# A change to a kernel

A Trainium2 kernel in raw Bass. Each change is traced through the code before it is run; then its result is given, and at the end why.

## The inputs

From the reference program:

~~~python
kernel_name = 'mk_xattn_seq_d4_seqx_r8_82c14f'
~~~

The reference program's inputs, by name, type and shape:

~~~text
x: float32 [32, 64, 128]
ctx_1024: float32 [32, 64, 128]
mask_BxSxS2_ik0: int32 [32, 64, 64]
mask_BxSxS2_if1: int32 [32, 64, 64]
mask_BxSxS_ik0: int32 [32, 64, 64]
mask_BxSxS2_ik1: int32 [32, 64, 64]
L0_xattn_sa_wq: float32 [128, 128]
L0_xattn_sa_bq: float32 [128]
L0_xattn_sa_wk: float32 [128, 128]
L0_xattn_sa_bk: float32 [128]
L0_xattn_sa_wv: float32 [128, 128]
L0_xattn_sa_bv: float32 [128]
L0_xattn_sa_wo: float32 [128, 128]
L0_xattn_sa_bo: float32 [128]
L0_xattn_ca_wq: float32 [128, 128]
L0_xattn_ca_bq: float32 [128]
L0_xattn_ca_wk: float32 [128, 128]
L0_xattn_ca_bk: float32 [128]
L0_xattn_ca_wv: float32 [128, 128]
L0_xattn_ca_bv: float32 [128]
L0_xattn_ca_wo: float32 [128, 128]
L0_xattn_ca_bo: float32 [128]
L0_xattn_ff_w1: float32 [128, 512]
L0_xattn_ff_b1: float32 [512]
L0_xattn_ff_w2: float32 [512, 128]
L0_xattn_ff_b2: float32 [128]
L0_xattn_ln1_g: float32 [128]
L0_xattn_ln1_b: float32 [128]
L0_xattn_ln2_g: float32 [128]
L0_xattn_ln2_b: float32 [128]
L0_xattn_ln3_g: float32 [128]
L0_xattn_ln3_b: float32 [128]
L1_xattn_norm1_w: float32 [128]
L1_xattn_norm2_w: float32 [128]
L1_xattn_norm3_w: float32 [128]
L1_xattn_sa_wq: float32 [128, 128]
L1_xattn_sa_wk: float32 [128, 128]
L1_xattn_sa_wv: float32 [128, 128]
L1_xattn_sa_wo: float32 [128, 128]
L1_xattn_ca_wq: float32 [128, 128]
L1_xattn_ca_wk: float32 [128, 128]
L1_xattn_ca_wv: float32 [128, 128]
L1_xattn_ca_wo: float32 [128, 128]
L1_xattn_gate_w: float32 [8, 128]
L1_xattn_exp_w1: float32 [8, 512, 128]
L1_xattn_exp_w2: float32 [8, 128, 512]
L1_xattn_sh_w1: float32 [512, 128]
L1_xattn_sh_w2: float32 [128, 512]
L2_xattn_Wq: float32 [128, 128]
L2_xattn_bq: float32 [128]
L2_xattn_Wk: float32 [128, 128]
L2_xattn_bk: float32 [128]
L2_xattn_Wv: float32 [128, 128]
L2_xattn_bv: float32 [128]
L2_xattn_Wo: float32 [128, 128]
L2_xattn_bo: float32 [128]
L2_xattn_ln_g: float32 [128]
L2_xattn_ln_b: float32 [128]
L3_xattn_W_q: float32 [128, 128]
L3_xattn_W_k: float32 [128, 128]
L3_xattn_W_v: float32 [128, 128]
L3_xattn_W_o: float32 [128, 128]
L3_xattn_w1: float32 [128, 128]
L3_xattn_b1: float32 [128]
L3_xattn_w2: float32 [128, 128]
L3_xattn_b2: float32 [128]
~~~

## The kernel

This version passes the check below. Parts that the changes do not touch are left out, as marked.

~~~python
from contextlib import ExitStack
import numpy as np
import concourse.bass as bass
from concourse import mybir
F32 = mybir.dt.float32
F32R = mybir.dt.float32r
BF16 = mybir.dt.bfloat16
I32 = mybir.dt.int32
U32 = mybir.dt.uint32
ACT = mybir.ActivationFunctionType
ALU = mybir.AluOpType
AX = mybir.AxisListType
B, S, D = 32, 64, 128
TOK = 2 * S
NP = B // 2
E, HID = 8, 512
HC = HID // 128
TILE = 512
NT = B * S // TILE
SUB = TILE // 128
NTOK = B * S
NB = (2 * NTOK + E * 127) // 128
JB = NB + 1
SPAN = (E * NTOK + E * 128) // (2 * NP)
WIDE = D + 2
NOWHERE = 1 << 20
LOOK = 8
EPS = 1e-5
NEG = -1e20
HEADS = [16, 16, 16, 16, 16, 8]
SELF = [True, False, True, False, False, False]
MASKED = [True, True, True, True, True, False]
POST = ["ln", "ln", "rms", "rms", "ln", "none"]
LN_BEFORE = [0, NP, 2 * NP, 2 * NP, 2 * NP, 3 * NP]
VECS = ["bq0", "bk0", "bq1", "bk1", "bq4", "bk4", "bv0", "bv1", "bv4",
        "g1", "b1", "g2", "b2", "n1", "n2", "n3", "gL2", "bL2", "ffb2", "l3b1", "l3b2"] + \
       [f"ffb1_{c}" for c in range(HC)]
VCOL = {name: n for n, name in enumerate(VECS)}
ROWS = ["g1", "b1", "g2", "b2", "g3", "b3", "gL2", "bL2", "bo0", "bo1", "bo4"]
ROW = {name: n for n, name in enumerate(ROWS)}
BIASED = {0: 0, 1: 1, 4: 2}
C_ID, C_J16, C_J8, C_IOTA, C_BASE = 0, 128, 132, 134, 142
C_STEP, C_UPTO, C_BLOCK = 150, 166, 230
C_O16 = C_BLOCK + JB
C_O8, C_END = C_O16 + 64, C_O16 + 96
OFF_PROJ, OFF_V, OFF_SCORE, OFF_PV, OFF_OUT, OFF_XT = 0, 1, 2, 3, 4, 5
OFF_F = 6
OFF_FY, OFF_FN, OFF_FB = 7, 8, 9
OFF_R1, OFF_R2, OFF_RP, OFF_RS = 6, 7, 8, 9
OFF_L3, OFF_ST = 7, 8
FF, RO, LAST = 1, 3, 5
STEADY = [6, 10, 10, NP, 8, 8]
LAST_OFF = OFF_FB
class Pair:
    def __init__(self, phase, i, half, parity):
        self.phase, self.i, self.p = phase, i, parity
        self.n = i + NP * phase
        self.half = half + NP // 2 * phase
def run_slots(eng, phases, slot, before=(), after=()):
    def fixed(s):
        def at(off):
            m = s - off
            if not 0 <= m < len(phases) * NP:
                return None
            i = m % NP
            return Pair(phases[m // NP], i, i // 2, i % 2)
        return at
    before, after = dict(before), dict(after)
    for part, phase in enumerate(phases):
        for s in range(STEADY[phase]):
            if part * NP + s in before:
                before[part * NP + s]()
            slot(fixed(part * NP + s))
            if part * NP + s in after:
                after[part * NP + s]()
        if STEADY[phase] == NP:
            continue
        with eng.Fori(STEADY[phase] // 2, NP // 2) as h:
            for u in range(2):
                def at(off, h=h, u=u):
                    return Pair(phase, 2 * h + (u - off), h + (u - off) // 2, (u - off) % 2)
                slot(at)
    for s in range(len(phases) * NP, len(phases) * NP + LAST_OFF):
        slot(fixed(s))
        if s in after:
            after[s]()
GROUPS = [[0, 1, 2, 3], [4, 5]]
def build(nc, a, out_t):
    ctx = ExitStack()
    with ctx:
        def sb(name, shape, dt=F32):
            return ctx.enter_context(nc.sbuf_tensor(name, shape, dt))
        def sem(name):
            return ctx.enter_context(nc.semaphore(name))
        cst = sb("cst", [128, C_END])
        before_in = sb("before_in", [128, 2, 128], BF16)
        idb = sb("idb", [128, 128], BF16)
        vec = sb("vec", [128, len(VECS)])
        rows = sb("rows", [128, len(ROWS), D])
        wat = sb("wat", [128, 6, 4, D])
        ffw1, ffw2 = sb("ffw1", [128, 1, HID]), sb("ffw2", [128, 1, HC, D])
        mow1, mow2 = sb("mow1", [128, 1 + E, HID]), sb("mow2", [128, 1 + E, HID])
        l3w1, l3w2 = sb("l3w1", [128, 1, D]), sb("l3w2", [128, 1, 1, D])
        gatew = sb("gatew", [128, 128])
        ident = cst[:, C_ID:C_ID + 128]
        iota, base = cst[:, C_IOTA:C_IOTA + E], cst[:, C_BASE:C_BASE + E]
        step128, block_no = cst[:, C_STEP:C_STEP + NP], cst[:, C_BLOCK:C_BLOCK + JB]
        upto = cst[:, C_UPTO:C_UPTO + E * E].rearrange("p (a b) -> p a b", a=E)
        x_tok = sb("x_tok", [128, NP, D])
        x_t = sb("x_t", [128, NP * TOK])
        row_bias = sb("row_bias", [128, 3, D])
        half_neg = sb("half_neg", [128, 1])
        zero_rows = sb("zero_rows", [32, SPAN // 32, WIDE])
        stage_x = sb("stage_x", [128, 2, TOK])
        stage_kv = sb("stage_kv", [128, 2, TOK])
        stage_m = sb("stage_m", [128, 2, 2 * S], I32)
        q_t, k_t = sb("q_t", [128, 2, TOK]), sb("k_t", [128, 2, TOK])
        k_by_j = sb("k_by_j", [128, 2, 4, TOK])
        prob = sb("prob", [128, 2, 16 * S])
        order_raw = prob[:, 1, 0:256].rearrange("p (a t) -> p a t", a=2)
        v_16 = sb("v_16", [128, 2, 2, 8, 32])
        v_8 = sb("v_8", [128, 2, 2, 4, 32])
        neg_m = sb("neg_m", [128, 2, 2, S], BF16)
        top = sb("top", [128, 2, 16])
        prob_t = sb("prob_t", [128, 2, 2, 512])
        inv = sb("inv", [128, 2, D])
        heads_t = sb("heads_t", [128, 2, TOK])
        y = sb("y", [128, 2, D])
        squares = sb("squares", [128, 2, D])
        stats = sb("stats", [128, 2, 6])
        moments = sb("moments", [128, 2, 2])
        spread = sb("spread", [128, 2, 1])
        rstd = sb("rstd", [128, 2, 1])
        normed = sb("normed", [128, 2, D])
        scaled = sb("scaled", [128, 2, D])
        token_rows = sb("token_rows", [128, NP, 2, WIDE])
        shared_h = sb("shared_h", [128, 2, HC, TILE])
        rows_in = sb("rows_in", [128, LOOK, WIDE])
        rows_t = sb("rows_t", [128, 2, D])
        hid = sb("hid", [128, 2, HID])
        hid_t = sb("hid_t", [128, 2, HID])
        rows_out = sb("rows_out", [128, LOOK, D])
        got = shared_h[:, :, :, :].rearrange("p a c t -> p (a c t)").rearrange("p (n i d) -> p n i d", i=NP, n=2)
        y2 = sb("y2", [128, 2, 2, D])
        sorted_rows = nc.dram_tensor("sorted_rows", [E * NTOK + E * 128, WIDE], F32).ap()
        expert_out = nc.dram_tensor("expert_out", [2 * NTOK, D], F32).ap()
        hid_f = sb("hid_f", [128, 2, HC, TOK])
        bv_cols = hid_f[:, 0, 0:3, :]
        sum_f = sb("sum_f", [128, 2, TOK])
        y_f = sb("y_f", [128, 2, D])
        stats_f = sb("stats_f", [128, 2, 6])
        mom_f = sb("mom_f", [128, 2, 2])
        spread_f, rstd_f = sb("spread_f", [128, 2, 1]), sb("rstd_f", [128, 2, 1])
        n_f, z_f, w_f = (sb(k, [128, 2, D]) for k in ("n_f", "z_f", "w_f"))
        meansq_f, rrms_f = sb("meansq_f", [128, 2, 1]), sb("rrms_f", [128, 2, 1])
        xn_f = sb("xn_f", [128, 2, D])
        hn_t = n_f
        logit = sb("logit", [128, 2, E])
        best = sb("best", [128, 2, 8])
        best_at = sb("best_at", [128, 2, 8], U32)
        best_f = sb("best_f", [128, 2, 8])
# ... lines 162 to 174 left out
        ps = ctx.enter_context(nc.psum_tensor("ps", [128, 8, 512], F32))
        B_PROJ, B_HEADS, B_OUT, B_F = 4, 5, 6, 7
        XT, FB, OUT, TURN = (slice(128 * n, 128 * n + 128) for n in range(4))
        B_SH, B_SY = (0, 1), (2, 3)
        B_XT, B_H, B_HT, B_Y = (0, 1), (2, 3), (4, 5), (6, 7)
        loaded = {k: sem(f"loaded_{k}") for k in ("small", "x_tok", "rows", "wat", "ff", "l3", "order", "mo")}
        set_zero, set_id, set_bv, set_order, set_mm, set_bias, set_rows = (
            sem(k) for k in ("set_zero", "set_id", "set_bv", "set_order", "set_mm", "set_bias", "set_rows"))
        ld_x = [sem(f"ld_x{p}") for p in range(2)]
        ld_kv = [sem(f"ld_kv{p}") for p in range(2)]
        ld_m = [sem(f"ld_m{p}") for p in range(2)]
        proj_d, vproj_d, score_d, pt0_d, pt1_d, pv_d, out_d, xt_d = (
            sem(k) for k in ("proj_d", "vproj_d", "score_d", "pt0_d", "pt1_d", "pv_d", "out_d", "xt_d"))
        q_e, k_e, v_e, exp_d, pt0_e, pt1_e, xt_e = (
            sem(k) for k in ("q_e", "k_e", "v_e", "exp_d", "pt0_e", "pt1_e", "xt_e"))
        top_d, sub_d, inv_d, heads_d, y_d, bns_d, agg_d, spread_d, norm_d = (
# ... lines 191 to 194 left out
        f_h, f_r, f_acc, f_o, f_turn, f_y, f_st, f_ag, f_sp, f_rs, f_nn, f_z, f_w, f_x, f_ms, f_rr, f_xn, f_back, f_xt = (
            sem(f"f_{k}") for k in ("h", "r", "acc", "o", "turn", "y", "st", "ag", "sp", "rs", "nn", "z", "w", "x",
                                    "ms", "rr", "xn", "back", "xt"))
# ... lines 198 to 203 left out
        s_h, s_act, s_acc, s_res = (sem(f"s_{k}") for k in ("h", "act", "acc", "res"))
# ... lines 205 to 209 left out
        c_1, c_y, c_t, c_xt, c_res = (sem(f"c_{k}") for k in ("1", "y", "t", "xt", "res"))
        stored = sem("stored")
        def v(name):
            return vec[:, VCOL[name]:VCOL[name] + 1]
        def heads(pair):
            return HEADS[pair.phase]
        def wait_apart(eng, sem_, value):
            eng.wait_ge(loaded["small"], 48)
            eng.wait_ge(sem_, value)
        def wait_pair(eng, sem_, pair, back=0, apart=False):
            if isinstance(pair.n, int) and pair.n - back < 0:
                return
            (wait_apart if apart else lambda e, *x: e.wait_ge(*x))(eng, sem_, pair.n + (1 - back))
        def wait_own(eng, sem_, pr, back=0, apart=False):
            if isinstance(pr.i, int) and pr.i - back < 0:
                return
            (wait_apart if apart else lambda e, *x: e.wait_ge(*x))(eng, sem_, pr.i + (1 - back))
        def own_ones(pair, k):
            at_ = C_O16 + 32 * k if heads(pair) == 16 else C_O8
            return cst[:, at_:at_ + 32]
        def row_buffer(pair):
            return token_rows[:, pair.i, 0, 0:D] if pair.phase == RO else normed[:, pair.p, :]
        load_at = {2 * NP + n: n for n in range(1 + E)}
        clears = 2 * NP
        def follows(at, off, phase):
            pr = at(off)
            return pr if pr is not None and pr.phase == phase else None
        block = ctx.enter_context(nc.Block())
        @block.sync
        def _(sp):
            sp.dma_start(wat[:, 0:1, :, :], a["wat"][:, 0:1, :, :]).then_inc(loaded["wat"], 16)
            sp.dma_start(vec[:, :], a["vec"]).then_inc(loaded["small"], 16)
            sp.dma_start(cst[:, :], a["cst"]).then_inc(loaded["small"], 16)
            sp.dma_start(order_raw, a["order"]).then_inc(loaded["order"], 16)
            sp.dma_start(gatew[:, :], a["gatew"]).then_inc(loaded["small"], 16)
            def load_ff():
                sp.dma_start(ffw1[:, :, :], a["ffw1"]).then_inc(loaded["ff"], 16)
                sp.dma_start(ffw2[:, :, :, :], a["ffw2"]).then_inc(loaded["ff"], 16)
            def load_expert(e):
                sp.dma_start(mow1[:, e, :], a["mow1"][:, e, :]).then_inc(loaded["mo"], 16)
                sp.dma_start(mow2[:, e, :], a["mow2"][:, e, :]).then_inc(loaded["mo"], 16)
            def load_last():
                sp.dma_start(l3w1[:, :, :], a["l3w1"]).then_inc(loaded["l3"], 16)
                sp.dma_start(l3w2[:, :, :, :], a["l3w2"]).then_inc(loaded["l3"], 16)
            masks = [a["m0"], a["m1"], a["m2"], a["m1"], a["m4"], None]
            def load(pr):
                ph, i, p = pr.phase, pr.i, pr.p
                if ph == FF + 1:
                    sp.wait_ge(f_xt, i + 1 if isinstance(i, int) else NP)
                elif ph == RO + 1:
                    sp.wait_ge(c_xt, i // 2 + 1 if isinstance(i, int) else NP // 2)
                wait_pair(sp, proj_d, pr, 2)
                if ph == 0:
                    tok = a["x_t"][bass.ds(i, 1), :, :].rearrange("a p t -> p (a t)")
                else:
                    tok = x_t[:, bass.ds(i * TOK, TOK)]
                sp.dma_start(stage_x[:, p, :], tok).then_inc(ld_x[p], 16)
                src = tok if SELF[ph] else a["ctx_t"][bass.ds(i, 1), :, :].rearrange("a p t -> p (a t)")
                wait_pair(sp, vproj_d, pr, 2)
                sp.dma_start(stage_kv[:, p, :], src).then_inc(ld_kv[p], 16)
                if MASKED[ph]:
                    wait_pair(sp, neg_d, pr, 2)
                    sp.dma_start(stage_m[:, p, :], masks[ph][bass.ds(i, 1), :, :].rearrange("a p t -> p (a t)"))\
                        .then_inc(ld_m[p], 16)
            def slot(at):
                pr = at(OFF_PROJ)
                if pr is not None:
                    load(pr)
                pr = follows(at, OFF_ST, LAST)
                if pr is not None:
                    wait_own(sp, l_y, pr)
                    cols = bass.ds(pr.i * TOK, TOK)
                    sp.dma_start(out_t[:, cols], x_t[:, cols]).then_inc(stored, 16)
            def load_rows(j):
                if j >= LOOK:
                    sp.wait_ge(st_rows[j % LOOK], 16 * (j // LOOK))
                row = sp.value_load(row_of[0:1, j:j + 1], min_val=0, max_val=E * NTOK + (E - 1) * 128)
                sp.dma_start(rows_in[:, j % LOOK, :], sorted_rows[bass.ds(row, 128), :]).then_inc(ld_rows[j % LOOK], 16)
            def blocks():
                sp.wait_ge(n_t, 1)
                sp.wait_ge(sent, 16 * 2 * NP)
                for j in range(NB):
                    load_rows(j)
            def fetch(k):
                if k == 0:
                    for q in range(LOOK):
                        sp.wait_ge(st_rows[q], 16 * len(range(q, NB, LOOK)))
                sp.dma_start(got[:, 0, 2 * k:2 * k + 2, :],
                             expert_out[256 * k:256 * k + 256, :].rearrange("(i p) d -> p i d", p=128)).then_inc(got_d[k], 16)
            run_slots(sp, GROUPS[0], slot,
                      {5: load_ff, NP: load_last, **{s: lambda e=e: load_expert(e) for s, e in load_at.items()}})
            blocks()
            for k in range(NP // 2):
                fetch(k)
            run_slots(sp, GROUPS[1], slot)
            sp.wait_ge(stored, 16 * NP)
        @block.gpsimd
        def _(pool):
            pool.memset(v_16[:, :, :, :, :], 0.0).then_inc(set_zero, 1)
            pool.memset(v_8[:, :, :, :, :], 0.0).then_inc(set_zero, 1)
            pool.memset(half_neg[:, :], -0.5).then_inc(set_zero, 1)
            pool.memset(zero_rows[:, :, 0:D], 0.0).then_inc(set_zero, 1)
            pool.memset(zero_rows[:, :, D:D + 1].bitcast(I32), NOWHERE).then_inc(set_zero, 1)
            pool.memset(zero_rows[:, :, D + 1:WIDE], 0.0).then_inc(set_zero, 1)
            pool.iota(token_rows[:, :, :, D:D + 1].rearrange("p i n d -> p i (n d)").bitcast(I32),
                      [[128, NP], [NTOK, 2]], base=0, channel_multiplier=1).then_inc(set_zero, 1)
            pool.memset(taken[:, 0, :], 0.0).then_inc(set_zero, 1)
            pool.wait_ge(set_zero, 8)
            pool.wait_ge(loaded["small"], 48)
            def slot(at):
                pr = follows(at, OFF_FN, FF)
                if pr is not None:
                    wait_own(pool, f_sp, pr)
                    wait_own(pool, f_nn, pr, 2)
                    pool.tensor_tensor(rstd_f[:, pr.p, :], spread_f[:, pr.p, :], half_neg[:, :], ALU.pow)\
                        .then_inc(f_rs, 1)
                pr = follows(at, OFF_FB, FF)
                if pr is not None:
                    wait_own(pool, f_ms, pr)
                    wait_own(pool, f_xn, pr, 2)
                    pool.tensor_tensor(rrms_f[:, pr.p, :], meansq_f[:, pr.p, :], half_neg[:, :], ALU.pow)\
                        .then_inc(f_rr, 1)
                pr = follows(at, OFF_FN, FF)
                if pr is not None:
                    p = pr.p
# ... lines 335 to 341 left out
                pr = at(OFF_XT)
                if pr is not None and POST[pr.phase] == "ln":
                    p = pr.p
                    g, b = {0: (rows[:, ROW["g1"], :], row_bias[:, 1, :]),
# ... lines 346 to 356 left out
                elif pr is not None and POST[pr.phase] == "rms":
                    wait_pair(pool, y_d, pr, 0, apart=True)
                    pool.tensor_copy(x_tok[:, pr.i, :], y[:, pr.p, :]).then_inc(res_d, 1)
                    if pr.phase == RO:
# ... lines 361 to 388 left out
                if pr is not None:
# ... lines 390 to 395 left out
                    for n in range(2):
                        pool.indirect_dma_start(sorted_rows, bass.IndirectOffsetOnAxis(place[:, i, n:n + 1], 0),
                                                token_rows[:, i, n, :], None).then_inc(sent, 16)
            def blocks():
                for j in range(NB):
                    pool.wait_ge(b_y, j + 1)
                    pool.indirect_dma_start(expert_out, bass.IndirectOffsetOnAxis(rows_in[:, j % LOOK, D:D + 1].bitcast(U32), 0),
                                            rows_out[:, j % LOOK, :], None, bounds_check=2 * NTOK - 1, oob_is_err=False)\
                        .then_inc(st_rows[j % LOOK], 16)
            def gathered(k):
                pool.wait_ge(c_y, k + 1)
                pool.tensor_tensor(x_tok[:, 2 * k:2 * k + 2, :], y2[:, k % 2, :, :],
                                   row_bias[:, 2:3, :].broadcast_to([128, 2, D]), ALU.add).then_inc(c_res, 1)
# ... lines 409 to 413 left out
        def _(pe):
            def bias_rows():
                pe.wait_ge(set_bv, 3)
                pe.wait_ge(loaded["wat"], 32)
                for ph, c in BIASED.items():
                    mm = pe.matmul(ps[:, B_OUT, c * D:(c + 1) * D], bv_cols[:, c, :], wat[:, ph, 3, :],
                                   start=True, stop=True)
                mm.then_inc(set_mm, 1)
            def bias_out():
                pe.wait_ge(set_bias, 1)
            pe.wait_ge(loaded["wat"], 16)
            pe.wait_ge(set_id, 1)
            def score_round(pr, r):
# ... lines 427 to 438 left out
            def slot(at):
# ... lines 440 to 460 left out
                if pr is not None:
                    p, npr = pr.p, heads(pr) // 2
                    wait_pair(pe, exp_d, pr)
                    for half, done in enumerate((pt0_d, pt1_d)):
# ... lines 465 to 469 left out
                        scored = at(OFF_SCORE)
                        if half == 0 and scored is not None:
                            score_round(scored, 1).then_inc(score_d, 1)
                pr = at(OFF_XT)
                if pr is not None:
                    wait_pair(pe, norm_d, pr)
                    if pr.phase == FF or pr.phase == FF + 1:
                        done = follows(at, OFF_FN, FF)
                        if done is not None:
                            wait_own(pe, f_y, done)
                    done = follows(at, OFF_FB, FF)
                    if done is not None:
                        wait_own(pe, f_xn, done)
                        pe.transpose(ps[:, B_OUT, FB], xn_f[:, done.p, :], ident).then_inc(f_back, 1)
                    pe.transpose(ps[:, B_OUT, XT], row_buffer(pr), ident).then_inc(xt_d, 1)
                pr = follows(at, OFF_RP, RO)
                if pr is not None:
                    wait_own(pe, r_c, pr)
                    if pr.i:
                        pe.wait_ge(r_t, pr.i)
                    else:
                        pe.wait_ge(set_order, 1)
                    wait_own(pe, r_k, pr, 1)
                    pe.wait_ge(r_lc, min(pr.i + 2, NP))
                    pe.matmul(ps[:, B_F, 256:256 + E], before_in[:, 0, :], chosen[:, pr.p, :], start=True, stop=False)
                    pe.matmul(ps[:, B_F, 256:256 + E], before_in[:, 1, :], taken[:, pr.i, :], start=False, stop=True)\
                        .then_inc(r_p, 1)
                pr = at(OFF_V)
                if pr is not None:
                    ph, p, dk = pr.phase, pr.p, D // heads(pr)
                    wait_pair(pe, k_e, pr)
                    wait_pair(pe, v_e, pr, 1)
                    wv = wat[:, ph, 2, :].rearrange("c (h par d) -> c par h d", par=2, d=dk)
                    for b in range(2):
                        for par in range(2):
                            mm = pe.matmul(ps[S * par:S * par + S, B_PROJ, 256 + 64 * b:320 + 64 * b]
                                           .rearrange("p (h d) -> p h d", d=dk),
                                           stage_kv[:, p, S * b:S * b + S], wv[:, par], start=True, stop=True,
                                           skip_group_check=True)
                    mm.then_inc(vproj_d, 1)
                pr = at(OFF_PROJ)
                if pr is not None:
                    ph, p = pr.phase, pr.p
                    pe.wait_ge(ld_x[p], 16 * (pr.half + 1))
                    pe.wait_ge(ld_kv[p], 16 * (pr.half + 1))
                    pe.matmul(ps[:, B_PROJ, 0:128], wat[:, ph, 0, :], stage_x[:, p, :], start=True, stop=True)
                    pe.matmul(ps[:, B_PROJ, 128:256], wat[:, ph, 1, :], stage_kv[:, p, :], start=True, stop=True)\
                        .then_inc(proj_d, 1)
                pr = at(OFF_SCORE)
                if pr is not None and at(OFF_PV) is None:
                    score_round(pr, 1).then_inc(score_d, 1)
                pr = at(OFF_OUT)
                if pr is not None:
                    wait_pair(pe, heads_d, pr)
                    before = at(OFF_XT)
                    if before is not None:
                        wait_pair(pe, xt_e, before)
                        before = follows(at, OFF_FB, FF)
                        if before is not None:
                            wait_own(pe, f_xt, before)
                    done = follows(at, OFF_FY, FF)
                    if done is not None:
                        wait_own(pe, f_o, done)
                        pe.transpose(ps[:, B_OUT, TURN], sum_f[:, done.p, :], ident).then_inc(f_turn, 1)
                    pe.matmul(ps[:, B_OUT, OUT], heads_t[:, pr.p, :], wat[:, pr.phase, 3, :], start=True, stop=True)\
                        .then_inc(out_d, 1)
                pr = follows(at, OFF_F, FF)
                if pr is not None:
                    x = x_t[:, bass.ds(pr.i * TOK, TOK)]
                    if isinstance(pr.i, int) and pr.i == 0:
                        pe.wait_ge(loaded["ff"], 32)
                    wait_own(pe, f_o, pr, 1)
                    wait_pair(pe, xt_e, pr)
                    for c in range(HC):
                        mm = pe.matmul(ps[:, B_F, c * 128:(c + 1) * 128], ffw1[:, 0, c * 128:(c + 1) * 128], x,
                                       start=True, stop=True)
                    mm.then_inc(f_h, 1)
                pr = follows(at, OFF_F, LAST)
                if pr is not None:
                    if isinstance(pr.i, int) and pr.i == 0:
                        pe.wait_ge(loaded["l3"], 32)
                    wait_own(pe, l_o, pr, 1)
                    wait_pair(pe, xt_e, pr)
                    pe.matmul(ps[:, B_F, 0:TOK], l3w1[:, 0, :], x_t[:, bass.ds(pr.i * TOK, TOK)], start=True, stop=True)\
                        .then_inc(l_h, 1)
                pr = follows(at, OFF_R1, RO)
                if pr is not None:
                    wait_own(pe, r_k, pr, OFF_RP - OFF_R1)
                    wait_own(pe, r_lc, pr, 1)
                    wait_own(pe, r_x, pr)
                    pe.matmul(ps[:, B_F, 128:128 + E], hn_t[:, pr.p, :], gatew[:, 0:E], start=True, stop=True)\
                        .then_inc(r_l, 1)
                pr = at(OFF_V)
# ... lines 563 to 574 left out
                if pr is not None:
# ... lines 576 to 582 left out
                    for b in range(2):
                        for k in range(step):
                            for g in range(4):
                                q = g * step + k
                                half, c = divmod(q, npr // 2)
                                mm = pe.matmul(ps[32 * g:32 * g + 32, B_HEADS, S * b:S * b + S],
                                               vb[:, p, b, q, :],
                                               prob_t[:, p, half, c * 128 + S * b:c * 128 + S * b + S],
                                               start=k == 0, stop=k == step - 1, skip_group_check=True)
                    for k in range(step):
                        for g in range(4):
                            half, c = divmod(g * step + k, npr // 2)
                            mm = pe.matmul(ps[32 * g:32 * g + 32, B_HEADS, 128:128 + TOK], own_ones(pr, k),
                                           prob_t[:, p, half, c * 128:c * 128 + TOK],
                                           start=k == 0, stop=k == step - 1, skip_group_check=True)
                    mm.then_inc(pv_d, 1)
            def count_all():
                pe.wait_ge(r_t, NP)
                pe.wait_ge(r_k, NP)
                pe.matmul(ps[:, B_F, 256:256 + E], before_in[:, 1, :], taken[:, NP, :], start=True, stop=True).then_inc(n_c, 1)
            def shared_in(t):
                if t == 0:
                    pe.wait_ge(loaded["mo"], 16 * 2 * (1 + E))
                    pe.wait_ge(pt1_e, NP * (RO + 1))
                pe.wait_ge(xt_e, NP * RO + SUB * (t + 1))
                for c in range(HC):
                    k = HC * t + c
                    if k >= 2:
                        pe.wait_ge(s_act, k - 1)
                    pe.matmul(ps[:, B_SH[k % 2], :], mow1[:, 0, c * 128:(c + 1) * 128], x_t[:, t * TILE:(t + 1) * TILE],
                              start=True, stop=True).then_inc(s_h, 1)
            def shared_out(t):
                pe.wait_ge(s_act, HC * (t + 1))
                if t >= 2:
                    pe.wait_ge(s_res, t - 1)
                for u in range(SUB):
                    for c in range(HC):
                        mm = pe.matmul(ps[:, B_SY[t % 2], u * 128:(u + 1) * 128], shared_h[:, t % 2, c, u * 128:(u + 1) * 128],
                                       mow2[:, 0, c * 128:(c + 1) * 128], start=c == 0, stop=c == HC - 1)
                mm.then_inc(s_acc, 1)
            def blocks():
                pe.wait_ge(n_t, 1)
                pe.wait_ge(s_act, HC * NT)
                pe.wait_ge(s_res, NT)
                expert = {}
                for s in range(NB + 3):
                    j = s
                    if j < NB:
                        expert[j] = pe.value_load(weight_of[0:1, j:j + 1], min_val=1, max_val=E)
                        pe.wait_ge(ld_rows[j % LOOK], 16 * (j // LOOK + 1))
                        if j >= 2:
                            pe.wait_ge(b_xs, j - 1)
                        pe.transpose(ps[:, B_XT[j % 2], 0:128], rows_in[:, j % LOOK, 0:D], ident).then_inc(b_xt, 1)
                    j = s - 1
                    if 0 <= j < NB:
                        pe.wait_ge(b_xs, j + 1)
                        if j >= 2:
                            pe.wait_ge(b_act, j - 1)
                        pe.matmul(ps[:, B_H[j % 2], :], rows_t[:, j % 2, :],
                                  mow1[:, bass.ds(expert[j], 1), :].rearrange("k e h -> k (e h)"), start=True, stop=True)\
                            .then_inc(b_h, 1)
                    j = s - 3
                    if j >= 0:
                        pe.wait_ge(b_te, j + 1)
                        if j >= 2:
                            pe.wait_ge(b_y, j - 1)
                        e = expert.pop(j)
                        for c in range(HC):
                            mm = pe.matmul(ps[:, B_Y[j % 2], 0:D], hid_t[:, j % 2, c * 128:(c + 1) * 128],
                                           mow2[:, bass.ds(e, 1), c * 128:(c + 1) * 128].rearrange("k e d -> k (e d)"),
                                           start=c == 0, stop=c == HC - 1)
                        mm.then_inc(b_acc, 1)
                    j = s - 2
                    if 0 <= j < NB:
                        pe.wait_ge(b_act, j + 1)
                        if j >= 2:
                            pe.wait_ge(b_te, j - 1)
                        for c in range(HC):
                            mm = pe.transpose(ps[:, B_HT[j % 2], c * 128:(c + 1) * 128], hid[:, j % 2, c * 128:(c + 1) * 128], ident)
                        mm.then_inc(b_t, 1)
            def back(k):
                pe.wait_ge(c_y, k + 1)
                if k:
                    pe.wait_ge(c_xt, k)
                for u in range(2):
                    mm = pe.transpose(ps[:, B_F, u * 128:(u + 1) * 128], y2[:, k % 2, u, :], ident)
                mm.then_inc(c_t, 1)
            drain = len(GROUPS[0]) * NP
            run_slots(pe, GROUPS[0], slot, {3: bias_rows, 4: bias_out},
                      {drain + 5: lambda: shared_in(0), drain + 6: lambda: shared_in(1), drain + 7: lambda: shared_out(0),
                       drain + 8: count_all})
            shared_in(2)
            shared_out(1)
            shared_in(3)
            shared_out(2)
            shared_out(3)
            blocks()
            back(0)
            run_slots(pe, GROUPS[1], slot, {s: lambda s=s: back(s) for s in range(1, NP // 2)})
        @block.scalar
        def _(act):
            act.wait_ge(loaded["small"], 48)
            act.dma_start(wat[:, 1:6, :, :], a["wat"][:, 1:6, :, :]).then_inc(loaded["wat"], 16)
            act.dma_start(rows[:, :, :], a["rows"].partition_broadcast(128)).then_inc(loaded["rows"], 16)
            act.dma_start(x_tok[:, :, :], a["x_tok"].rearrange("i p d -> p i d")).then_inc(loaded["x_tok"], 16)
            act.wait_ge(set_zero, 2)
            biases = {0: ("bq0", "bk0"), 1: ("bq1", "bk1"), 4: ("bq4", "bk4")}
            def clear(pr):
                if isinstance(pr.i, int) and pr.i == 0 and pr.phase == 0:
                    act.wait_ge(set_zero, 6)
                n = pr.i * SPAN if pr.phase == 0 else pr.i * SPAN + NP * SPAN
                act.dma_start(sorted_rows[bass.ds(n, SPAN), :].rearrange("(p k) d -> p k d", p=32), zero_rows[:, :, :])\
                    .then_inc(set_rows, 16)
            def slot(at):
                pr = at(OFF_PROJ)
                if pr is not None and pr.phase < 2:
                    clear(pr)
                pr = follows(at, OFF_FY, FF)
                if pr is not None:
                    wait_own(act, f_acc, pr)
# ... lines 703 to 720 left out
                if pr is not None:
# ... lines 722 to 724 left out
                    if ph == RO:
                        wait_own(act, r_l, pr, 2)
                        act.activation(hn_t[:, pr.p, :], src, ACT.Copy, scale=v("n3")).then_inc(r_x, 1)
                    if POST[ph] == "ln":
                        g, b = {0: ("g1", "b1"), 1: ("g2", "b2"), 4: ("gL2", "bL2")}[ph]
                        act.activation(dst, src, ACT.Identity, bias=v(b), scale=v(g)).then_inc(xt_e, 1)
                    elif POST[ph] == "rms":
                        act.activation(dst, src, ACT.Copy, scale=v({2: "n2", 3: "n3"}[ph])).then_inc(xt_e, 1)
                    else:
                        act.activation(dst, src, ACT.Copy).then_inc(xt_e, 1)
                pr = follows(at, OFF_FB, FF)
                if pr is not None:
                    wait_own(act, f_back, pr)
                    act.activation(x_t[:, bass.ds(pr.i * TOK, TOK)], ps[:, B_OUT, FB], ACT.Copy, scale=v("n1"))\
                        .then_inc(f_xt, 1)
                pr = at(OFF_PROJ)
                if pr is not None:
                    p = pr.p
                    wait_pair(act, proj_d, pr)
                    wait_pair(act, score_d, pr, 2)
                    for n, (dst, done) in enumerate(((q_t, q_e), (k_t, k_e))):
                        src = ps[:, B_PROJ, 128 * n:128 * n + 128]
                        if pr.phase in biases:
                            act.activation(dst[:, p, :], src, ACT.Identity, bias=v(biases[pr.phase][n])).then_inc(done, 1)
                        else:
                            act.activation(dst[:, p, :], src, ACT.Copy).then_inc(done, 1)
                pr = follows(at, OFF_F, FF)
                if pr is not None:
# ... lines 753 to 795 left out
                if pr is not None and POST[pr.phase] != "ln":
# ... lines 797 to 802 left out
                    else:
                        act.wait_ge(res_d, LAST * NP - 1 if isinstance(pr.i, int) and pr.i == 0 else LAST * NP)
                        wait_pair(act, y_d, pr)
                        act.activation(normed[:, p, :], y[:, p, :], ACT.Copy).then_inc(norm_d, 1)
            def shared(t):
                if t >= 2:
                    act.wait_ge(s_acc, t - 1)
                for c in range(HC):
                    k = HC * t + c
                    act.wait_ge(s_h, k + 1)
                    act.activation(shared_h[:, t % 2, c, :], ps[:, B_SH[k % 2], :], ACT.Silu).then_inc(s_act, 1)
            def blocks():
                for s in range(NB + 1):
                    j = s
                    if j < NB:
                        act.wait_ge(b_xt, j + 1)
                        if j >= 2:
                            act.wait_ge(b_h, j - 1)
                        act.activation(rows_t[:, j % 2, :], ps[:, B_XT[j % 2], 0:128], ACT.Copy, scale=v("n3")).then_inc(b_xs, 1)
                    j = s - 1
                    if j >= 0:
                        act.wait_ge(b_h, j + 1)
                        if j >= 2:
                            act.wait_ge(b_t, j - 1)
                        act.activation(hid[:, j % 2, :], ps[:, B_H[j % 2], :], ACT.Silu).then_inc(b_act, 1)
            def fetch(k):
                if k == 0:
                    for q in range(LOOK):
                        act.wait_ge(st_rows[q], 16 * len(range(q, NB, LOOK)))
                act.dma_start(got[:, 1, 2 * k:2 * k + 2, :],
                             expert_out[NTOK + 256 * k:NTOK + 256 * k + 256, :].rearrange("(i p) d -> p i d", p=128)).then_inc(got_d[k], 16)
            def back(k):
                act.wait_ge(c_t, k + 1)
                act.activation(x_t[:, 2 * k * TOK:(2 * k + 2) * TOK], ps[:, B_F, 0:2 * TOK], ACT.Copy).then_inc(c_xt, 1)
            drain = len(GROUPS[0]) * NP
            run_slots(act, GROUPS[0], slot, after={drain + 5: lambda: shared(0), drain + 6: lambda: shared(1)})
# ... lines 839 to 846 left out
        def _(dve):
# ... lines 848 to 854 left out
            def residuals():
                dve.wait_ge(set_mm, 1)
                dve.wait_ge(loaded["rows"], 16)
                bo = rows[:, ROW["bo0"]:ROW["bo0"] + 3, :]
                dve.tensor_tensor(row_bias[:, :, :], ps[:, B_OUT, 0:3 * D].rearrange("p (c d) -> p c d", c=3), bo, ALU.add)\
                    .then_inc(set_bias, 1)
                dve.wait_ge(set_bias, 1)
                dve.tensor_tensor(row_bias[:, 1, :], row_bias[:, 1, :], rows[:, ROW["b1"], :], ALU.add).then_inc(set_bias, 1)
                dve.wait_ge(loaded["x_tok"], 16)
                dve.tensor_tensor(x_tok[:, :, :], x_tok[:, :, :], row_bias[:, 0:1, :].broadcast_to([128, NP, D]), ALU.add)\
                    .then_inc(set_bias, 1)
                dve.wait_ge(set_bias, 3)
            def slot(at):
# ... lines 868 to 906 left out
                if pr is not None and MASKED[pr.phase]:
                    p = pr.p
                    dve.wait_ge(ld_m[p], 16 * (pr.half + 1))
                    wait_pair(dve, mask_d, pr, 2)
                    dve.tensor_scalar(neg_m[:, p, :, :], stage_m[:, p, :].rearrange("p (a k) -> p a k", a=2), 0, None, ALU.is_equal)\
# ... lines 912 to 949 left out
                if one is not None:
                    wait_own(dve, r_lc, one, apart=True)
                    dve.max(best[:, p, :], logit[:, p, :]).then_inc(r_mx, 1)
                if two is not None:
# ... lines 954 to 961 left out
                if one is not None:
                    wait_own(dve, r_mx, one, apart=True)
                    dve.max_index(best_at[:, p, :], best[:, p, :], logit[:, p, :]).then_inc(r_ix, 1)
                    dve.tensor_tensor(gap[:, p, :], best[:, p, 1:2], best[:, p, 0:1], ALU.subtract).then_inc(r_gap, 1)
                pr = at(OFF_OUT)
                if pr is not None:
# ... lines 968 to 970 left out
                    if ph > 0:
                        if ph == FF + 1:
                            wait_own(dve, f_x, pr)
                        elif ph == RO + 1:
                            dve.wait_ge(c_res, pr.i // 2 + 1 if isinstance(pr.i, int) else NP // 2)
                        else:
                            dve.wait_ge(res_d, RES_BEFORE[ph - 1] + 1 + pr.i)
# ... lines 978 to 981 left out
                if pr is not None:
                    p, ph = pr.p, pr.phase
                    if POST[ph] == "ln":
                        wait_pair(dve, y_d, pr)
                        dve.bn_stats(stats[:, p, :], y[:, p, :]).then_inc(bns_d, 1)
                        wait_pair(dve, bns_d, pr, apart=True)
                        dve.bn_aggr(moments[:, p, :], stats[:, p, :]).then_inc(agg_d, 1)
                        wait_pair(dve, agg_d, pr)
# ... lines 990 to 995 left out
                if pr is not None:
# ... lines 997 to 1002 left out
                    dve.bn_stats(stats_f[:, p, :], y_f[:, p, :]).then_inc(f_st, 1)
                    wait_own(dve, f_st, pr, apart=True)
                    dve.bn_aggr(mom_f[:, p, :], stats_f[:, p, :]).then_inc(f_ag, 1)
                    wait_own(dve, f_ag, pr)
# ... lines 1007 to 1018 left out
            def shared(t):
                dve.wait_ge(s_acc, t + 1)
                dve.wait_ge(res_d, RES_BEFORE[RO] + SUB * (t + 1))
                dve.tensor_tensor(x_tok[:, SUB * t:SUB * t + SUB, :], ps[:, B_SY[t % 2], :].rearrange("p (s d) -> p s d", s=SUB),
                                  x_tok[:, SUB * t:SUB * t + SUB, :], ALU.add).then_inc(s_res, 1)
            def after_own(step):
                dve.wait_ge(loaded["small"], 48)
                dve.wait_ge(n_d, step)
            def block_table():
                wide = [128, JB, E]
                dve.wait_ge(n_c, 1)
                dve.tensor_copy(count[:, :], ps[:, B_F, 256:256 + E]).then_inc(n_d, 1)
                after_own(1)
                dve.tensor_tensor(fills[:, :, :], count[:, :].unsqueeze(2).broadcast_to([128, E, NP]),
                                  step128.unsqueeze(1).broadcast_to([128, E, NP]), ALU.is_gt).then_inc(n_d, 1)
                after_own(2)
                dve.tensor_reduce(n_blocks[:, :], fills[:, :, :], AX.X, ALU.add).then_inc(n_d, 1)
                after_own(3)
                dve.tensor_tensor(sums[:, :, :], n_blocks[:, :].unsqueeze(1).broadcast_to([128, E, E]), upto, ALU.mult)\
                    .then_inc(n_d, 1)
                after_own(4)
                dve.tensor_reduce(end[:, :], sums[:, :, :], AX.X, ALU.add).then_inc(n_d, 1)
                after_own(5)
                dve.tensor_tensor(past[:, :, :], end[:, :].unsqueeze(1).broadcast_to(wide),
                                  block_no.unsqueeze(2).broadcast_to(wide), ALU.is_le).then_inc(n_d, 1)
                after_own(6)
                dve.tensor_reduce(own[:, :], past[:, :, :], AX.X, ALU.add).then_inc(n_d, 1)
                dve.tensor_tensor(past_n[:, :, :], past[:, :, :], n_blocks[:, :].unsqueeze(1).broadcast_to(wide), ALU.mult)\
                    .then_inc(n_d, 1)
                after_own(8)
                dve.tensor_scalar(own_f[:, :], own[:, :], float(E - 1), 1.0, ALU.min, ALU.add).then_inc(n_d, 1)
                dve.tensor_reduce(start[:, :], past_n[:, :, :], AX.X, ALU.add).then_inc(n_d, 1)
                after_own(10)
                dve.tensor_copy(weight_of[:, :], own_f[:, :]).then_inc(n_d, 1)
                dve.tensor_tensor(start[:, :], block_no, start[:, :], ALU.subtract).then_inc(n_d, 1)
                after_own(12)
                dve.tensor_scalar(start[:, :], start[:, :], 128.0, None, ALU.mult).then_inc(n_d, 1)
                after_own(13)
                dve.tensor_scalar(row_f[:, :], own[:, :], float(NTOK), None, ALU.mult).then_inc(n_d, 1)
                after_own(14)
                dve.tensor_tensor(row_f[:, :], row_f[:, :], start[:, :], ALU.add).then_inc(n_d, 1)
                after_own(15)
                dve.tensor_copy(row_of[:, :], row_f[:, :]).then_inc(n_t, 1)
            def blocks():
                for s in range(NB + 1):
                    j = s - 1
                    if j >= 0:
                        dve.wait_ge(b_acc, j + 1)
                        if j >= LOOK:
                            dve.wait_ge(st_rows[j % LOOK], 16 * (j // LOOK))
                        dve.tensor_scalar(rows_out[:, j % LOOK, :], ps[:, B_Y[j % 2], 0:D], rows_in[:, j % LOOK, D + 1:WIDE], None,
                                          ALU.mult).then_inc(b_y, 1)
                    j = s
                    if j < NB:
                        dve.wait_ge(b_t, j + 1)
                        if j >= 2:
                            dve.wait_ge(b_acc, j - 1)
                        dve.tensor_copy(hid_t[:, j % 2, :], ps[:, B_HT[j % 2], :]).then_inc(b_te, 1)
            def combine(k):
                pairs = slice(2 * k, 2 * k + 2)
                dve.wait_ge(got_d[k], 32)
                if k == 0:
                    dve.wait_ge(s_res, NT)
                if k >= 2:
                    dve.wait_ge(c_t, k - 1)
                    dve.wait_ge(c_res, k - 1)
                dve.tensor_tensor(x_tok[:, pairs, :], got[:, 0, pairs, :], x_tok[:, pairs, :], ALU.add).then_inc(c_1, 1)
                dve.wait_ge(c_1, k + 1)
                dve.tensor_tensor(y2[:, k % 2, :, :], got[:, 1, pairs, :], x_tok[:, pairs, :], ALU.add).then_inc(c_y, 1)
            drain = len(GROUPS[0]) * NP
            run_slots(dve, GROUPS[0], slot, {4: residuals}, {drain + 7: lambda: shared(0)})
            block_table()
            shared(1)
            shared(2)
            shared(3)
            blocks()
            dve.sem_inc(bns_d, 2 * NP)
            dve.sem_inc(agg_d, 2 * NP)
            combine(0)
            run_slots(dve, GROUPS[1], slot, {s: lambda s=s: combine(s) for s in range(1, NP // 2)})
RES_BEFORE = [NP * sum(k != "none" for k in POST[:n]) for n in range(len(POST))]
def constants():
    r = np.arange(128)
    cst = np.zeros((128, C_END), np.float32)
    cst[:, C_ID:C_ID + 128] = np.eye(128)
    cst[:, C_J16:C_J16 + 4] = r[:, None] % 32 // 8 == np.arange(4)
    cst[:, C_J8:C_J8 + 2] = r[:, None] % 32 // 16 == np.arange(2)
    cst[:, C_IOTA:C_IOTA + E] = np.arange(E)
    par, col = r[:, None] // S, np.arange(32)
    for k in range(2):
        cst[:, C_O16 + 32 * k:C_O16 + 32 * k + 32] = col // 8 == 2 * k + par
    cst[:, C_O8:C_O8 + 32] = col // 16 == par
    cst[:, C_BASE:C_BASE + E] = NTOK * np.arange(E)
    cst[:, C_STEP:C_STEP + NP] = 128 * np.arange(NP)
# ... lines 1113 to 1116 left out
def both_ways(mask):
    m = mask.reshape(NP, 2, S, S)
    return np.stack([m, m[:, ::-1]], axis=3).reshape(NP, TOK, 2 * S)
def kernel(**inputs):
# ... lines 1121 to 1124 left out
    cst, order = constants()
    wat = np.stack([
        np.stack([L0["sa_wq"], L0["sa_wk"], L0["sa_wv"], L0["sa_wo"]]),
        np.stack([L0["ca_wq"], L0["ca_wk"], L0["ca_wv"], L0["ca_wo"]]),
# ... lines 1129 to 1168 left out
    for name, arr in arrays.items():
        arr = np.ascontiguousarray(arr)
        feed[f"in_{name}"] = arr
        aps[name] = nc.dram_tensor(f"in_{name}", arr.shape, mybir.dt.from_np(arr.dtype), kind="ExternalInput").ap()
    out_t = nc.dram_tensor("out_t", [D, NP * TOK], F32, kind="ExternalOutput").ap()
# ... lines 1174 to 1177 left out
~~~

## The check

Each version is built for the chip and then run in the instruction-level simulator with its race detector on. The run must end, and the outputs must be finite and agree with the reference within bounds. A version can fail by a data race, a semaphore race, a deadlock, NaN or inf, wrong values, a read of memory that it has not written, or a refusal by the build. The simulator fills memory that was never written with NaN and refuses most reads of bytes that still belong to an earlier tile. The race detector takes semaphore waits and drains, with what follows from them, as order. Queue order serves between TensorE's matmuls and transposes, except in the row-tile case below; on another engine it does not order a compute instruction's write after an earlier compute instruction's read, whatever the distance. It also counts as data races, when nothing orders them, two engines on one PSUM bank and 32-partition quadrant, reads included; two matmuls from different row tiles of one tiling mode into one bank and quadrant; and two Pool instructions in which different Q7 cores both read or both write the same 16 partitions, the cores being counted from each operand's start partition. A wait on an engine's compute instruction covers its earlier compute instructions. Most reads of SBUF or PSUM bytes last written under another tensor's name are refused, padding included.

## Change 1, to the kernel above

~~~diff
--- before.py
+++ after.py
@@ -111,7 +111,6 @@
         row_bias = sb("row_bias", [128, 3, D])
         half_neg = sb("half_neg", [128, 1])
         zero_rows = sb("zero_rows", [32, SPAN // 32, WIDE])
-        stage_x = sb("stage_x", [128, 2, TOK])
         stage_kv = sb("stage_kv", [128, 2, TOK])
         stage_m = sb("stage_m", [128, 2, 2 * S], I32)
         q_t, k_t = sb("q_t", [128, 2, TOK]), sb("k_t", [128, 2, TOK])
@@ -140,7 +139,7 @@
         hid = sb("hid", [128, 2, HID])
         hid_t = sb("hid_t", [128, 2, HID])
         rows_out = sb("rows_out", [128, LOOK, D])
-        got = shared_h[:, :, :, :].rearrange("p a c t -> p (a c t)").rearrange("p (n i d) -> p n i d", i=NP, n=2)
+        got = mow1[:, 1:1 + E, :].rearrange("p e h -> p (e h)").rearrange("p (n i d) -> p n i d", i=NP, n=2)
         y2 = sb("y2", [128, 2, 2, D])
         sorted_rows = nc.dram_tensor("sorted_rows", [E * NTOK + E * 128, WIDE], F32).ap()
         expert_out = nc.dram_tensor("expert_out", [2 * NTOK, D], F32).ap()
@@ -254,17 +253,17 @@
             masks = [a["m0"], a["m1"], a["m2"], a["m1"], a["m4"], None]
             def load(pr):
                 ph, i, p = pr.phase, pr.i, pr.p
-                if ph == FF + 1:
-                    sp.wait_ge(f_xt, i + 1 if isinstance(i, int) else NP)
-                elif ph == RO + 1:
-                    sp.wait_ge(c_xt, i // 2 + 1 if isinstance(i, int) else NP // 2)
-                wait_pair(sp, proj_d, pr, 2)
+                kept = x_t[:, bass.ds(i * TOK, TOK)]
                 if ph == 0:
-                    tok = a["x_t"][bass.ds(i, 1), :, :].rearrange("a p t -> p (a t)")
+                    src = a["x_t"][bass.ds(i, 1), :, :].rearrange("a p t -> p (a t)")
+                    wait_pair(sp, proj_d, pr, 2)
+                    sp.dma_start(kept, src).then_inc(ld_x[p], 16)
+                elif SELF[ph]:
+                    if ph == FF + 1:
+                        sp.wait_ge(f_xt, i + 1 if isinstance(i, int) else NP)
+                    src = kept
                 else:
-                    tok = x_t[:, bass.ds(i * TOK, TOK)]
-                sp.dma_start(stage_x[:, p, :], tok).then_inc(ld_x[p], 16)
-                src = tok if SELF[ph] else a["ctx_t"][bass.ds(i, 1), :, :].rearrange("a p t -> p (a t)")
+                    src = a["ctx_t"][bass.ds(i, 1), :, :].rearrange("a p t -> p (a t)")
                 wait_pair(sp, vproj_d, pr, 2)
                 sp.dma_start(stage_kv[:, p, :], src).then_inc(ld_kv[p], 16)
                 if MASKED[ph]:
@@ -273,7 +272,7 @@
                         .then_inc(ld_m[p], 16)
             def slot(at):
                 pr = at(OFF_PROJ)
-                if pr is not None:
+                if pr is not None and not (pr.phase == RO + 1 and isinstance(pr.i, int) and pr.i < 2):
                     load(pr)
                 pr = follows(at, OFF_ST, LAST)
                 if pr is not None:
@@ -299,6 +298,8 @@
             run_slots(sp, GROUPS[0], slot,
                       {5: load_ff, NP: load_last, **{s: lambda e=e: load_expert(e) for s, e in load_at.items()}})
             blocks()
+            for i in range(2):
+                load(Pair(RO + 1, i, 0, i))
             for k in range(NP // 2):
                 fetch(k)
             run_slots(sp, GROUPS[1], slot)
@@ -510,9 +511,16 @@
                 pr = at(OFF_PROJ)
                 if pr is not None:
                     ph, p = pr.phase, pr.p
-                    pe.wait_ge(ld_x[p], 16 * (pr.half + 1))
+                    if ph == 0:
+                        pe.wait_ge(ld_x[p], 16 * (pr.half + 1))
+                    elif ph == FF + 1:
+                        wait_own(pe, f_xt, pr)
+                    elif ph == RO + 1:
+                        pe.wait_ge(c_xt, pr.i // 2 + 1 if isinstance(pr.i, int) else NP // 2)
+                    else:
+                        wait_pair(pe, xt_e, pr, NP)
                     pe.wait_ge(ld_kv[p], 16 * (pr.half + 1))
-                    pe.matmul(ps[:, B_PROJ, 0:128], wat[:, ph, 0, :], stage_x[:, p, :], start=True, stop=True)
+                    pe.matmul(ps[:, B_PROJ, 0:128], wat[:, ph, 0, :], x_t[:, bass.ds(pr.i * TOK, TOK)], start=True, stop=True)
                     pe.matmul(ps[:, B_PROJ, 128:256], wat[:, ph, 1, :], stage_kv[:, p, :], start=True, stop=True)\
                         .then_inc(proj_d, 1)
                 pr = at(OFF_SCORE)
@@ -623,7 +631,7 @@
             def blocks():
                 pe.wait_ge(n_t, 1)
                 pe.wait_ge(s_act, HC * NT)
-                pe.wait_ge(s_res, NT)
+                pe.wait_ge(s_res, 2)
                 expert = {}
                 for s in range(NB + 3):
                     j = s
@@ -674,9 +682,9 @@
             shared_in(2)
             shared_out(1)
             shared_in(3)
+            blocks()
             shared_out(2)
             shared_out(3)
-            blocks()
             back(0)
             run_slots(pe, GROUPS[1], slot, {s: lambda s=s: back(s) for s in range(1, NP // 2)})
         @block.scalar
@@ -1089,9 +1097,9 @@
             run_slots(dve, GROUPS[0], slot, {4: residuals}, {drain + 7: lambda: shared(0)})
             block_table()
             shared(1)
+            blocks()
             shared(2)
             shared(3)
-            blocks()
             dve.sem_inc(bns_d, 2 * NP)
             dve.sem_inc(agg_d, 2 * NP)
             combine(0)
~~~

### Trace

1. The hunks, in order.
   - `stage_x` is removed (2×128 fp32, 1 KiB per partition).
   - `got` becomes a view of `mow1[:, 1:9, :]` in place of `shared_h`.
   - SP `load`: phase 0 loads straight into `x_t` with `ld_x`, and the other phases load only `stage_kv` and `stage_m`. The `c_xt` wait goes, and `f_xt` stays for phase 2 only.
   - SP `slot` skips phase 4 pairs 0 and 1. They are loaded after `blocks()` and before `fetch`.
   - PE projection reads `x_t` and waits on `ld_x`, `f_xt`, `c_xt` or `xt_e` by phase.
   - PE `blocks` waits for `s_res` 2 instead of 4.
   - PE runs `blocks()` before `shared_out(2)` and `shared_out(3)`, and DVE runs it before `shared(2)` and `shared(3)`.

2. Shape of `got`. `mow1[:, 1:1 + E, :]` is 8×512 = 4096 contiguous elements per partition, and n=2, i=16, d=128 also gives 4096. It is a view of one tensor, so no foreign name is read. Space shrinks.

3. Can a fetch overwrite expert weights still in use? SP and ACT both wait, in `fetch(0)`, for `st_rows[q]` to reach 16 times the number of blocks on each q. Each of those scatters follows `pool.wait_ge(b_y, j + 1)`. `b_y` follows `b_acc`, and PE issues the `b_acc` matmuls of block j after its `b_h` matmul. The last block's scatter therefore lies behind every read of `mow1[:, 1:9]`. `shared_in` reads only `mow1[:, 0, ...]`, which is outside `got`, and `shared_out` reads `mow2`. The load of the weights is ordered by PE's `loaded["mo"]` wait. Combine reads `got` after `got_d[k]` 32, both DMAs. No overlap remains.

4. Does `shared_h` survive until the late `shared_out(2)`? ACT's `shared(2)` writes half 0 after `s_acc` 1, and `shared(3)` writes half 1 after `s_acc` 2. PE reaches `s_acc` 2 with `shared_out(1)`, ahead of `shared_in(3)`. Nothing writes `shared_h` afterwards, because `got` has moved. The data stands through blocks.

5. PSUM during blocks.
   - Blocks use banks 0/1 (XT), 2/3 (H), 4/5 (HT) and 6/7 (Y). The shared expert uses 0/1 and 2/3.
   - PE waits `s_act` 16, so ACT has read all of banks 0/1.
   - It waits `s_res` 2. DVE's `shared(0)` and `shared(1)` have then read banks 2 and 3, and only those two `shared_out` calls precede blocks. The constant 2 is exactly right.
   - Bank 7 was read by `block_table`, covered by `n_t`.

6. PSUM after blocks. `shared_out(2)` writes bank 2, which ACT reads as B_H. PE's last transpose stage waits `b_act` for j = NB−1, so ACT's reads of banks 2/3 are complete. DVE reads bank 2 after `s_acc` 3 and bank 3 after `s_acc` 4. Could the phase 4 scores or projections reach banks still read by `shared(3)`? PE runs `back(0)` first, which waits `c_y` 1. DVE increments that after `shared(3)`, and `combine(0)` itself waits `s_res` 4. That wait also covers DVE's reads of banks 4 to 7 in its blocks, including bank 7, which `back(0)` writes.

7. Deadlock among the moved blocks. DVE goes through the block table (`n_c` comes from `count_all`), then `shared(1)` (`s_acc` 2, before PE blocks), then blocks, then `shared(2)`. PE goes through `shared_out(1)`, `shared_in(3)`, blocks, `shared_out(2)`. Apart from the waits inside the two `blocks()`, which feed each other, each wait of one on the other is met by an item at the same place or earlier in the other list. ACT's order after its drain slots is left out; its printed `shared(3)` needs only `s_acc` 2.

8. Phase 0 loads. SP writes `x_t` columns of pair i and increments `ld_x[i%2]`, and PE waits `16 * (pr.half + 1)`: 16 for i = 0 and 1, 64 for i = 7, 128 for i = 15. Eight loads per parity match. `wait_pair(sp, proj_d, pr, 2)` lets only one load per `ld_x` semaphore be outstanding. `stage_kv` of phase 0 comes from DRAM. ACT's later write of the same `x_t` columns comes at offset 5. It copies the transpose that PE signals with `xt_d`, and PE queued that after the projection. The ACT wait line is left out; the dataflow needs it.

9. Direct reads in later phases.
   - Phase 1, i=0: n=16, `wait_pair(pe, xt_e, pr, NP)` asks 1, phase 0's pair 0. A middle trip, n=26, asks 11, and n=31 asks 16.
   - Phase 3, n=48, asks 33, which is phase 2's first pair. Phase 5, n=80, asks 65, phase 4's first. Every branch of the XT code increments `xt_e` once per pair.
   - Phase 2 waits `f_xt` i+1, the final FF write. Pair 0's comes at slot 16+9=25 and its reader at slot 32, so PE cannot be waiting on its own later work.
   - PE's read precedes the same phase's write of the same columns through the same PE queue and `xt_d`.

10. Phase 2 `stage_kv` copies from `x_t`. SP waits `f_xt` for integer i, or else waits for `f_xt` as the loop form asks, `NP`. In the loop, i≥10 asks 16. PE's 16th FB at slot 16+15+9=40 lies before the loop's first slot, 42 (`STEADY[2]` = 10). The later ACT overwrite comes after PE's `ld_kv` wait.

11. Phase 4 waits. PE asks `c_xt` i//2+1 on fixed slots 0 to 7: 1,1,2,2,3,3,4,4. `back(0)` precedes slot 0 and `back(s)` follows slot s, so `c_xt` 2 at slot 2 needs `back(1)`, already issued after slot 1. The loop at slot 8 asks 8, and `back(7)` has been issued. The earlier version had the same need through `ld_x`, so ACT's unseen placement meets the same demand.

12. Early phase 4 loads. `Pair(RO + 1, i, 0, i)` gives n=64 and 65, half=32, parity 0 and 1. The waits are `vproj_d` 63 and 64, and `neg_d` 63 and 64, all supplied by phases 0 to 3. Then `ld_kv[p]` reaches 33×16=528, which is PE's `16 * (32 + 1)`. The mask load matches on `ld_m`. Slots 0 and 1 skip exactly these two; loop indices are not `int`, so none else is skipped. They read `ctx_t`, not `x_t`, so dropping `c_xt` there leaves no unguarded read.

13. The removed `proj_d` wait for phases above 0. Does `stage_kv` get overwritten while the K projection reads it? SP waits `vproj_d` for pair n−2. The vproj matmuls are issued one slot after that pair's projection, and the Trainium skill's TensorE page says matmuls complete in program order. The wait covers both.

14. Operand legality: the projection's moving operand `x_t[:, bass.ds(...)]` is the form the FF matmul already takes, fp32 with 128 columns, at partition 0 on SBUF.

15. Weighing. No fault was found. The riskiest new access is the late `shared_out` into banks 2/3 against the phase 4 work, closed by `pe.wait_ge(c_y, k + 1)` in `back(0)`. Next is `got` over the expert weights, closed by the `st_rows` waits. Left-out lines that could still name `stage_x` or `ld_x` are the residual risk. The forecast is a pass.

Verdict before the run: it passes the check (chance of passing: 86 in 100).

### Result

The version passed the check. It also gave the right result on a Trainium2 chip.

## Why change 1 passed

A near version failed with a semaphore race:

~~~text
SemaphoreRace: SP (I-63) increments semaphore 115:ld_x0 from 16 to 32 and is not ordered after PE (I-2536)'s wait for it >= 16, which can be met by SP (I-57) (incremented it to 16) and also by this update: on hardware the wait may pass after either.
~~~

From that version to this one:

~~~diff
--- before.py
+++ after.py
@@ -257,4 +257,5 @@
                 if ph == 0:
                     src = a["x_t"][bass.ds(i, 1), :, :].rearrange("a p t -> p (a t)")
+                    wait_pair(sp, proj_d, pr, 2)
                     sp.dma_start(kept, src).then_inc(ld_x[p], 16)
                 elif SELF[ph]:
~~~

The easiest place to break was `ld_x`. Phase 0 now writes each pair into its own columns of `x_t`, so no buffer reuse calls for a wait. The two semaphores are still reused every second pair.

The line that keeps this right is `wait_pair(sp, proj_d, pr, 2)`, before `sp.dma_start(kept, src).then_inc(ld_x[p], 16)`. For pair 2 it asks `proj_d` >= 1. PE gives that only after its pair 0 wait for `ld_x0` >= 16 and the projection.

The near version lacks only that line. Pairs 0 and 1 meet no wait there, and pair 2's `vproj_d` wait stands after the x load. SP therefore issues I-63 freely, which raises `ld_x0` from 16 to 32. The message says that PE's wait I-2536 for >= 16 can be met by I-57 and also by I-63. By the code these are likely the loads of pairs 0 and 2.

The deciding rule lies behind the message: an increment that can also meet a wait, and that the wait did not count, must be ordered after the wait or after the increments that the wait counted. I-63 is ordered after neither. The Trainium skill's DMA page gives the chip's reason: when DMAs in flight share a semaphore, early engine completions of one fill the count of another. The near version on a chip is not run.

The kernel before the change had the same wait, ahead of its `stage_x` load.

The trace in hindsight. The forecast was right. Step 8 decided it: the `proj_d` wait "lets only one load per `ld_x` semaphore be outstanding", which is exactly what the near version lost.

Step 11 is false in "`back(s)` follows slot s" and "already issued after slot 1". The dictionary is passed in the `before` position of `run_slots`, so `back(1)` runs before slot 1 and `back(7)` before slot 7. The `c_xt` demands 1,1,2,2,3,3,4,4 and then 8 are still met. Step 7 is false in "needs only `s_acc` 2": ACT's printed `shared(3)` also waits for `s_h` 13 to 16. PE gives those in `shared_in(3)`, before its blocks, so the step's conclusion stands.

Steps 7, 8 and 11 leaned on left-out ACT lines. The pass settles for the simulator step 15's doubt that hidden lines might still name `stage_x` or `ld_x`; the chip run gave the right result.

To carry over. When a staging buffer is dropped and its loads go to separate columns, check whether the wait that guarded the buffer also kept a reused DMA semaphore to one load in flight; if so, and a wait still asks for only part of the loads' count, it, or another wait that orders the load after the earlier load's increment, must stay ahead of the load, unless each load in flight gets its own semaphore.
